# A change to a kernel

A Trainium2 kernel in raw Bass. Each change is traced through the code before it is run; then its result is given, and at the end why.

## The inputs

From the reference program:

~~~python
kernel_name = 'mk_xattn_ffn_d2_seqx_r4_06b957'
~~~

The reference program's inputs, by name, type and shape:

~~~text
x: float32 [4, 512, 512]
fside_BxS2xS2_0: float32 [4, 512, 512]
ctx_1024: float32 [4, 512, 256]
L0_ffn_lut: float32 [16]
L0_ffn_gate_idx: int32 [1376, 512]
L0_ffn_up_idx: int32 [1376, 512]
L0_ffn_down_idx: int32 [512, 1376]
L1_xattn_in_proj_w: float32 [512, 256]
L1_xattn_conv_w: float32 [512, 1, 4]
L1_xattn_conv_b: float32 [512]
L1_xattn_x_proj_w: float32 [48, 512]
L1_xattn_dt_proj_w: float32 [512, 16]
L1_xattn_dt_proj_b: float32 [512]
L1_xattn_A_log: float32 [512, 16]
L1_xattn_D: float32 [512]
L1_ffn_gate_w: float32 [512, 32]
L1_ffn_w_gate: float32 [32, 512, 192]
L1_ffn_w_up: float32 [32, 512, 192]
L1_ffn_w_down: float32 [32, 192, 512]
~~~

## The kernel

This version passes the check below. Parts that the changes do not touch are left out, as marked.

~~~python
import math
from contextlib import ExitStack
import concourse.bass as bass
from concourse import mybir
P = 128
F32 = mybir.dt.float32
F32R = mybir.dt.float32r
BF16 = mybir.dt.bfloat16
I32 = mybir.dt.int32
U32 = mybir.dt.uint32
ALU = mybir.AluOpType
ACT = mybir.ActivationFunctionType
AX_X = mybir.AxisListType.X
NB, S, D = 4, 512, 512
DC = D // P
TT = S // P
DM = 256
MC = DM // P
NST = 16
RANK = 16
XD = RANK + 2 * NST
INTER = 1376
CH = -(-INTER // P)
# ... lines 24 to 26 left out
PITCH = 560
NOBODY = 65536
class Link:
    def __init__(self, eng, sem, base=0):
        self.eng, self.sem, self.base, self.n = eng, sem, base, 0
    def __call__(self, ins):
        ins.then_inc(self.sem, 1)
        self.n += 1
        self.eng.wait_ge(self.sem, self.base + self.n)
START = 4
def need(eng, sem, n, more=0):
# ... lines 38 to 53 left out
def fill(eng, s, zero, i, n, filled):
    eng.dma_start(s["XG"][0:XROWS, :].rearrange("(p r) n -> p r n", p=P)[:, bass.ds(i, n), :],
                  zero[:, :].unsqueeze(1).to_broadcast([P, n, PITCH])).then_inc(filled, 16)
# ... lines 57 to 59 left out
GU = 256
PAIRS = 8
ROWS_H = P // 2
WHALVES = 2 * CH
SLOTS = PAIRS * WHALVES
# ... lines 65 to 70 stand in the diff
AFTER = ({"x_cols": 4, "w_cols": 4, "x_rows": 4, "w_rows": 4, "w_max": 0, "x_back": 3, "w_scale": 0, "w_back": 3,
# ... lines 72 to 110 left out
        return self.readers[self.first[n, stage] + pairs_of(n, stage) - 1][1]
# ... lines 112 to 123 stand in the diff
        eps = sb("eps_col", [P, 1], F32)
        power = sb("power", [P, TT], F32)
        half = sb("half", [P, DC], F32)
        zero = sb("zero", [P, TT], F32)
# ... lines 128 to 136 stand in the diff
        lutlo = sb("lutlo", [P, PAIRS], F32R)
# ... lines 138 to 170 stand in the diff
        nmr = sb("nmr", [P, TT], F32)
# ... lines 172 to 175 left out
        sc = sb("sc", [P, 2, DC], F32)
# ... lines 177 to 182 stand in the diff
        lut_in = sem("lut_in")
# ... lines 184 to 186 left out
        x_in = [sem(f"x_in{q}") for q in range(2)]
        w_in = sem("w_in")
        c_in = sem("c_in")
        pool_made = sem("pool_made")
        pool_link = sem("pool_link")
# ... lines 192 to 210 left out
        bc_out = sem("bc_out")
        u_out = sem("u_out")
        dt_out = sem("dt_out")
# ... lines 214 to 223 left out
        dg_ready = sem("dg_ready")
# ... lines 225 to 231 stand in the diff
            return Q[:, 2 * (use % 2):2 * (use % 2) + 2, :]
        def chunks(n):
            return DC if n % 2 == 0 else GU // P
# ... lines 235 to 238 left out
        def _(sp):
# ... lines 240 to 246 left out
            def store_w(h):
                i, k = divmod(h, 2)
                sp.wait_ge(evicted, 3 * h + 3)
                for q in range(2):
                    sp.dma_start(s["W"][i][k * ROWS_H:(k + 1) * ROWS_H, q * WCH:(q + 1) * WCH],
                                 wst[q * ROWS_H:(q + 1) * ROWS_H, h % 2, :, :].rearrange("p a n -> p (a n)").bitcast(F32)
                                 ).then_inc(w_out[h % 2], 16)
# ... lines 254 to 260 stand in the diff
                sp.dma_start(wt[:, :, :], d["fw"][b].rearrange("(t p) n -> p t n", p=P)).then_inc(w_in, 16)
            def load_c(b):
                if b > 0:
                    sp.wait_ge(pair_full, uses(2 * b - 1, "w_cols")[-1] + 1)
                sp.dma_start(ct[:, :, :], d["ctx"][b].rearrange("(t p) n -> p t n", p=P)).then_inc(c_in, 16)
            def load_ctx(b):
                if b > 0:
                    sp.wait_ge(in_ready, DC * b)
# ... lines 269 to 275 stand in the diff
            def store_dt(b):
                sp.wait_ge(du_ready, 2 * b + 2)
                sp.dma_start(s["DT"][b], v[:, :, :]).then_inc(dt_out, 16)
                sp.dma_start(s["DU"][b], w1[:, :, :]).then_inc(dt_out, 16)
            sp.dma_start(lut[:, :, :].rearrange("p j k -> p (j k)"), d["lut"].rearrange("(a n) -> a n", a=1).to_broadcast([P, 16])).then_inc(lut_in, 16)
            load_idx(0)
            load_x(0)
            load_w(0)
            load_idx(1)
# ... lines 285 to 293 stand in the diff
                    store_w(t // PAIRS - 1)
# ... lines 295 to 300 left out
                if o == 9 and b > 0 and b + 1 < NB:
                    load_x(b + 1)
                if po == 18 and pb + 1 < NB:
                    load_ctx(pb + 1)
                if po == 22 and pb < NB:
# ... lines 306 to 315 stand in the diff
            nc.gpsimd.memset(zeros[:, 0:D], 0.0).then_inc(pool_made, 1)
            nc.gpsimd.memset(zeros[:, D:D + 1].bitcast(I32), NOBODY).then_inc(pool_made, 1)
            nc.gpsimd.memset(zeros[:, D + 1:PITCH], 0.0).then_inc(pool_made, 1)
            nc.gpsimd.memset(ident[:, :], 0.0).then_inc(pool_made, 1)
            nc.gpsimd.memset(ident2[:, :], 0.0).then_inc(pool_made, 1)
            nc.gpsimd.iota(kcoli[:, :], pattern=[[2, PAIRS]], base=0, channel_multiplier=0).then_inc(pool_made, 1)
            pool.wait_ge(pool_made, 6)
            nc.gpsimd.affine_select(out=ident[:, :], in_=ident[:, :], compare_op=ALU.not_equal, fill=1.0, base=0,
                                    pattern=[[-1, P]], channel_multiplier=1).then_inc(pool_made, 1)
            nc.gpsimd.affine_select(out=ident2[:, :], in_=ident2[:, :], compare_op=ALU.not_equal, fill=1.0, base=0,
                                    pattern=[[-1, ROWS_H]], channel_multiplier=1).then_inc(pool_made, 1)
            pool.wait_ge(pool_made, 8)
            nc.gpsimd.affine_select(out=ident2[:, :], in_=ident2[:, :], compare_op=ALU.not_equal, fill=1.0, base=-ROWS_H,
                                    pattern=[[-1, ROWS_H]], channel_multiplier=1).then_inc(pool_made, 1)
            for m, x in ((ones, 1.0), (eps, EPS), (power, -0.5), (half, 0.5), (zero, 0.0), (magic, MAGIC), (away, -MAGIC),
                         (one, 1.0)):
                nc.gpsimd.memset(m[:, :], x).then_inc(pool_made, 1)
# ... lines 333 to 479 left out
        def _(act):
            act.dma_start(inT[:, :, :], d["inT"].rearrange("(k p) n -> p k n", p=P)).then_inc(small_in, 16)
# ... lines 482 to 486 left out
            act.wait_ge(pool_made, 17)
# ... lines 488 to 494 stand in the diff
                if h > 1:
                    act.wait_ge(w_out[h % 2], 32 * (h // 2))
                for n in range(3):
                    nc.scalar.activation(wst[:, h % 2, n, :], L[:, n, :], ACT.Copy).then_inc(evicted, 1)
# ... lines 499 to 507 left out
            def silu_of_conv(b, m):
                k = DC * b + m
                act.wait_ge(conv_ready, k + 1)
                if b > 0:
                    act.wait_ge(u_out, 16 * b)
# ... lines 513 to 576 left out
            def quantise(n, stage, q, r):
                W = chunks(n) * P
                per = 2 * D // W
                for i, use in enumerate(uses(n, stage)):
                    act.wait_ge(inv_ready, inv_count(n, q) - pairs_of(n, stage) + i + 1)
                    rows = pair(use).rearrange("p a n -> p (a n)")
                    for k in range(per):
                        t = per * i + k
                        last = nc.scalar.activation(r[:, t, 0:W], rows[:, k * W:(k + 1) * W], ACT.Identity,
                                                    bias=magic[:, :], scale=inv[:, q, t:t + 1])
                    last.then_inc(by["act"], 1)
            def whole(n, stage, xT):
                for i, use in enumerate(uses(n, stage)):
                    act.wait_ge(pair_full, use + 1)
                    nc.scalar.activation(xT[:, 2 * i:2 * i + 2, :], pair(use), ACT.Identity,
                                         bias=away[:, :]).then_inc(by["act"], 1)
            normalise(0)
            for n in range(LINEARS):
# ... lines 595 to 610 left out
                nc.scalar.activation(wscB[:, :], pair(use)[:, 0, :], ACT.Copy).then_inc(by["act"], 1)
                whole(n, "w_back", wqT)
                aside(after["w_back"])
                if lin == 0:
                    act.wait_ge(by["dve"], uses.read(n, "product"))
                    nc.scalar.activation(sg[:, :, :], h[:, :, 0:GU], ACT.Silu).then_inc(silu_ready, 1)
# ... lines 617 to 619 left out
            act.wait_ge(bc_out, 16 * NB)
        @block.vector
        def _(dve):
            link = Link(dve, dve_link)
            dve.wait_ge(pool_made, 17)
# ... lines 625 to 631 stand in the diff
                last.then_inc(var_ready, 1)
            def one_hot(t):
                h, j = divmod(t, PAIRS)
# ... lines 635 to 640 left out
            def other_taps(b, m):
# ... lines 642 to 649 left out
                nc.vector.scalar_tensor_tensor(out=cv[:, k % 2, 3:S], in0=J[:, 0:S - 3], scalar=convw[:, m, 0:1],
                                               in1=cv[:, k % 2, 3:S], op0=ALU.mult, op1=ALU.add).then_inc(conv_ready, 1)
# ... lines 652 to 721 left out
            for n in range(LINEARS):
# ... lines 723 to 745 left out
                for i, use in enumerate(uses(n, "product")):
                    dve.wait_ge(pair_full, use + 1)
                    for t in range(2):
                        last = nc.vector.scalar_tensor_tensor(out=h[:, 2 * i + t, :], in0=pair(use)[:, t, :],
                                                              scalar=xsc[:, 0, 2 * i + t:2 * i + t + 1], in1=wscB[:, :],
                                                              op0=ALU.mult, op1=ALU.mult)
                    last.then_inc(by["dve"], 1)
                dve.wait_ge(by["dve"], uses.read(n, "product"))
                if lin == 0:
                    aside(2)
                    dve.wait_ge(silu_ready, b + 1)
# ... lines 757 to 763 stand in the diff
UNITS = GROUPS * DC
HALF = S // 2
HT = TT // 2
HALVES = 2 * CH
# ... lines 768 to 773 left out
STBUF = 3
HBUF = 4
HN = NG // 2
E_N = 32
# ... lines 778 to 781 left out
CAP = 2 * (NB * S * TOP // E_N)
STRIDE = CAP + 4
# ... lines 784 to 787 left out
EW = DC * GUC
RW = EW + 2 * D
# ... lines 790 to 803 left out
FIRST_BYTE = 16512
LAST_BYTE = 229344
class Place:
    def __init__(self, nc, prefix, first, end):
        self.nc, self.prefix, self.at, self.end = nc, prefix, first, end
    def __call__(self, name, shape, dt):
        size = math.prod(shape[1:]) * (2 if dt == BF16 else 4)
        h = self.nc.alloc_sbuf_tensor_at(self.prefix + name, shape, dt, offset=self.at)
        self.at += -(-size // 32) * 32
        assert self.at <= self.end, (name, self.at, self.end)
        return h
# ... lines 815 to 820 left out
def downs_of_slot(g):
    l = g % UNITS
    if l == Z_SLOT - 1:
# ... lines 824 to 830 stand in the diff
        sems, over_sems = [], []
        def sem(name):
            sems.append(ctx.enter_context(nc.semaphore("late_" + name)))
            return sems[-1]
        def over_sem(name):
            over_sems.append(ctx.enter_context(nc.semaphore("over_" + name)))
            return over_sems[-1]
        ident_at = FIRST_BYTE
        state_at = ident_at + 2048
        weight_at = state_at + 94208
# ... lines 841 to 846 stand in the diff
# ... lines 847 to 850 left out
        stats = few("stats", [P, 3, TT, 6], F32)
# ... lines 852 to 859 stand in the diff
        st = sb("st", [P, STBUF, NG, S], F32)
        sb = Place(nc, "moe_", state_at, weight_at)
        XB = sb("XB", [P, TILES, PITCH], F32)
# ... lines 863 to 865 left out
        sb = Place(nc, "moe_", state_at + TILES * PITCH * 4, weight_at)
        rT = sb("rT", [P, 2, DC, S], F32)
        sb = Place(nc, "mix_", weight_at, half_at)
# ... lines 869 to 872 left out
        sb = Place(nc, "moe_", weight_at, half_at)
        whi = sb("whi", [P, 2, RW], F32R)
        wlo = sb("wlo", [P, 2, RW], F32R)
# ... lines 876 to 883 stand in the diff
        ha = sb("ha", [P, 2, HALF_U], F32)
        hc = sb("hc", [P, 2, HALF_U], F32)
# ... lines 886 to 892 stand in the diff
        alo = sb("alo", [P, 2, UNIT], F32R)
        chl = sb("chl", [P, 2, UNIT], F32R)
        sb = Place(nc, "moe_", small_at, small_at + 16384)
        onesb = sb("onesb", [P, P], BF16)
        tri = sb("tri", [P, P], BF16)
        last_rowi = sb("last_rowi", [P, E_N], I32)
        last_row = sb("last_row", [P, E_N], F32)
        gw = sb("gw", [P, DC, E_N], F32)
# ... lines 901 to 913 left out
        sb = Place(nc, "moe_", small_at + 16384, LAST_BYTE)
        ys = sb("ys", [P, YBUF, D], F32)
        sb = Place(nc, "moe_", state_at, state_at + TILES * PITCH * 4)
# ... lines 917 to 928 left out
        const_in = sem("const_in")
        pool_made = sem("pool_made")
        a_made = sem("a_made")
        x_in = [sem(f"x_in{i}") for i in range(2)]
        dt_du_in = [sem(f"dt_du_in{i}") for i in range(2)]
        u_in = [sem(f"u_in{i}") for i in range(2)]
        b_in = [sem(f"b_in{i}") for i in range(GROUPS)]
# ... lines 936 to 941 left out
        pool_link = sem("pool_link")
# ... lines 943 to 953 left out
        dbu_ready = sem("dbu_ready")
        scanned = sem("scanned")
        prod_ready = sem("prod_ready")
        unit_done = sem("unit_done")
# ... lines 958 to 964 left out
# ... lines 965 to 972 stand in the diff
# ... lines 973 to 1022 left out
        block = ctx.enter_context(nc.Block())
        part = [slice(0, EW // 2), slice(EW // 2, EW), slice(EW, RW)]
# ... lines 1025 to 1030 stand in the diff
            return len(range(q, n, YBUF)) - stored(q, n)
        def row_of(n):
            e, j = divmod(n, NT)
            return e * STRIDE + P * j, TILE_ROWS[j]
        def more_than_unit(eng):
            _, loaded = nc.values_load_multi_w_load_instructions(flag[0:1, bass.ds(0, 1), 0:1], engines=[eng.engine])
            return loaded[0].with_bounds(min_val=0, max_val=NB * S)
        def all_out(eng, n):
            for q in range(YBUF):
                if n <= LATE_TILES:
                    eng.wait_ge(y_stored[q], 16 * stored(q, n))
                elif added(q, n):
                    eng.wait_ge(y_added[q], 16 * added(q, n))
# ... lines 1044 to 1049 left out
        def _(sp):
            def load_column(b, c):
                k = DC * b + c
                n = k // 2
                if n > 0:
                    sp.wait_ge(da_ready, GROUPS * NG * (k - 1))
                sp.dma_start(dt[:, k % 2, :], s["DT"][b][:, c, :]).then_inc(dt_du_in[k % 2], 16)
                if n > 0:
                    sp.wait_ge(dbu_ready, GROUPS * (k - 1))
                sp.dma_start(du[:, k % 2, :], s["DU"][b][:, c, :]).then_inc(dt_du_in[k % 2], 16)
            def load_u(b, c):
                k = DC * b + c
                if k > 1:
                    sp.wait_ge(unit_done, GROUPS * (k - 1))
                sp.dma_start(u[:, k % 2, :], s["U"][b][:, c, :]).then_inc(u_in[k % 2], 16)
            def load_b(b, q):
                if b > 0:
                    sp.wait_ge(dbu_ready, UNITS * (b - 1) + GROUPS * (DC - 1) + q + 1)
                sp.dma_start(Bb[:, q, :, :], s["BC"][b][NG * q:NG * q + NG, :].unsqueeze(0).to_broadcast([P, NG, S])
                             ).then_inc(b_in[q], 16)
            def load_c(b, q):
                if b > 0:
                    sp.wait_ge(prod_ready, 2 * (UNITS * (b - 1) + GROUPS * (DC - 1) + q + 1))
                sp.dma_start(Cb[:, q, :, :],
                             s["BC"][b][NST + NG * q:NST + NG * q + NG, :].unsqueeze(0).to_broadcast([P, NG, S])
                             ).then_inc(c_in[q], 16)
# ... lines 1076 to 1081 stand in the diff
                    for q in range(2):
                        sp.wait_ge(w_out[q], 32 * (j + 1))
                if j >= UPBUF:
                    sp.wait_ge(gu_ready, 2 * (j - UPBUF) + 2)
                sp.dma_start(wup[:, j % UPBUF, :, :].bitcast(F32),
                             s["W"][j % CH].rearrange("p (v n) -> p v n", v=2)[:, :, 0:UPW]).then_inc(up_in[j % UPBUF], 16)
            def load_down(j):
                if j < CH:
                    for q in range(2):
                        sp.wait_ge(w_out[q], 32 * (j + 1))
                if j >= DNBUF:
                    sp.wait_ge(half_done, 2 * (j - DNBUF) + 2)
                sp.dma_start(wdn[:, j % DNBUF, :, :].bitcast(F32),
                             s["W"][j % CH].rearrange("p (v n) -> p v n", v=2)[:, :, UPW:WCH]).then_inc(dn_in[j % DNBUF], 16)
# ... lines 1096 to 1098 left out
            def store_xn(b):
                sp.wait_ge(norm_ready[2], TT * b + TT)
# ... lines 1101 to 1116 stand in the diff
            load_down(1)
            load_column(0, 1)
# ... lines 1119 to 1193 left out
            for b in range(NB - 1):
                sp.wait_ge(dbu_ready, ALL - NB + b + 2)
                sp.wait_ge(xn_out, 16 * b + 16)
# ... lines 1197 to 1203 stand in the diff
            sp.wait_ge(half_done, NB * HALVES)
# ... lines 1205 to 1236 left out
            sp.wait_ge(filled, 16 * (FILLS + 2))
            all_out(sp, NT * E_N)
            sp.wait_ge(late_added, 16 * LATE_TILES)
# ... lines 1240 to 1245 stand in the diff
            nc.gpsimd.memset(ident[:, :], 0.0).then_inc(pool_made, 1)
# ... lines 1247 to 1266 stand in the diff
                link(nc.gpsimd.tensor_tensor(rstd[:, w, :], rstd[:, w, :], power[:, :], ALU.pow))
                link(nc.gpsimd.tensor_tensor(nmr[:, w, :], mv[:, w, :, 0], rstd[:, w, :], ALU.mult))
                nc.gpsimd.tensor_tensor(nmr[:, w, :], zero[:, :], nmr[:, w, :], ALU.subtract).then_inc(rstd_ready[w], 1)
            def last_scale(w, p):
# ... lines 1271 to 1274 left out
                nc.gpsimd.tensor_tensor(nmr[:, w, own], nmr[:, w, own], rstd[:, w, own], ALU.mult).then_inc(rstd_ready[w], 1)
            def z_by_tanh(b, t):
                pool.wait_ge(tz_ready, TT * b + t + 1)
                tz = xt[:, b % 2, t, :]
# ... lines 1279 to 1290 stand in the diff
                                        oob_is_err=False).then_inc(sent[k], 16)
# ... lines 1292 to 1300 left out
            def add_result(e, j):
# ... lines 1302 to 1304 left out
                pool.indirect_dma_start(out=out_rows,
                                        out_offset=bass.IndirectOffsetOnAxis(ap=meta[0:rows, e % MBUF, j, 0:1].bitcast(U32), axis=0),
                                        in_=ys[0:rows, n % YBUF, :], in_offset=None, bounds_check=NB * S - 1,
                                        oob_is_err=False, compute_op=ALU.add).then_inc(y_added[n % YBUF], 16)
            def add_late(i):
# ... lines 1310 to 1314 left out
                pool.indirect_dma_start(out=s["LS"],
# ... lines 1316 to 1322 stand in the diff
                    scale_and_shift(0, b)
                if l == 3 and b > 0:
                    scale_and_shift(1, b - 1)
                if g < ALL - 1:
                    inputs_product(g + 1)
# ... lines 1328 to 1334 left out
            pool.wait_ge(prod_ready, 2 * ALL)
            nc.gpsimd.iota(XB[:, :, D:D + 1].bitcast(I32), pattern=[[P, TILES], [1, 1]], base=0,
                           channel_multiplier=1).then_inc(ids_made, 1)
            nc.gpsimd.memset(XB[:, :, D + META:PITCH], 0.0).then_inc(ids_made, 1)
# ... lines 1339 to 1381 left out
        def _(pe):
# ... lines 1383 to 1469 left out
            def choice_transposes(b, t):
# ... lines 1471 to 1482 left out
                    last = nc.tensor.transpose(stage[:, c * P:(c + 1) * P], XB[:, n, c * P:(c + 1) * P], ident[:, :])
# ... lines 1484 to 1490 stand in the diff
                if b > 1 and t == 0:
                    pe.wait_ge(yz_ready, NB)
                pe.wait_ge(rT_copied, TT * b + t + 1)
                for c in range(DC):
                    last = nc.tensor.matmul(choice_bank(b, 0, t, t + 1), rT[:, b % 2, c, t * P:(t + 1) * P], gw[:, c, :],
# ... lines 1496 to 1498 left out
            def transposes_and_logits(b):
                for t in range(TT + 1):
                    if t < TT:
                        choice_transposes(b, t)
                    if t > 0:
# ... lines 1504 to 1510 stand in the diff
                                     mask[:, i, :].unsqueeze(1).to_broadcast([P, TT, E_N]), start=(i == 0), stop=False)
                pe.wait_ge(mask_ready, b + 1)
                for t in range(TT - 1):
                    nc.tensor.matmul(choice_bank(b, 1, t + 1, TT), onesb[:, :],
                                     mask[:, b * TT + t, :].unsqueeze(1).to_broadcast([P, TT - 1 - t, E_N]),
# ... lines 1516 to 1589 left out
            def tile_down(e, j):
# ... lines 1591 to 1604 left out
                w1, w2 = slice(EW, EW + D), slice(EW + D, RW)
# ... lines 1606 to 1638 left out
            with pe.If(n > UNIT):
                pe.wait_ge(ys_ready, NT * E_N)
                with pe.Fori(0, E_N) as e:
                    for j in range(OVER_T):
# ... lines 1643 to 1658 left out
                        w1, w2 = slice(EW, EW + D), slice(EW + D, RW)
                        steps = [(ahi[:, 0, tok], whi[:, 0, w1]), (alo[:, 0, tok], whi[:, 0, w1]),
                                 (ahi[:, 0, tok], wlo[:, 0, w1]), (chl[:, 0, tok], whi[:, 0, w2]),
# ... lines 1662 to 1664 left out
                        last.then_inc(o_y, 1)
# ... lines 1666 to 1672 stand in the diff
            act.wait_ge(a_made, 2)
            def decay(step):
                g, n = divmod(step, NG)
                if g >= ALL:
# ... lines 1677 to 1683 stand in the diff
                nc.scalar.activation(dA, dt[:, k % 2, :], ACT.Exp, scale=A[:, c, m:m + 1]).then_inc(da_ready, 1)
# ... lines 1685 to 1697 left out
                                     scale=dskip[:, k % DC:k % DC + 1]).then_inc(ud_ready, 1)
# ... lines 1699 to 1704 stand in the diff
            def normalise(w, b, x, t):
# ... lines 1706 to 1717 left out
            def tanh_z(b, t):
                act.wait_ge(norm_ready[1], TT * b + t + 1)
                act.wait_ge(x2_ready, b + 1)
                nc.scalar.activation(xt[:, b % 2, t, :], xn[:, t, :], ACT.Tanh, scale=0.5).then_inc(tz_ready, 1)
# ... lines 1722 to 1925 left out
            with act.If(n > UNIT):
                all_out(act, NT * E_N)
                with act.Fori(0, E_N) as e:
# ... lines 1929 to 1931 left out
                    for j in range(OVER_T):
# ... lines 1933 to 1945 left out
                        nc.scalar.activation(ys[0:OVER_R, 0, :], YY[0:OVER_R, 0, :], ACT.Copy,
# ... lines 1947 to 1953 stand in the diff
                    last = nc.vector.bn_stats(stats[:, w, t, :], x[:, t, :])
                link(last)
            def aggregate(w):
                for t in range(TT):
                    last = nc.vector.bn_aggr(mv[:, w, t, :], stats[:, w, t, :])
                last.then_inc(var_ready[w], 1)
            def hidden(i):
# ... lines 1961 to 1963 left out
                nc.vector.scalar_tensor_tensor(out=hf[:, i % 2, :], in0=th[:, i % 2, :], scalar=0.5,
                                               in1=G[:, i % 2, 1, :], op0=ALU.mult, op1=ALU.mult).then_inc(h_ready, 1)
# ... lines 1966 to 1971 left out
            def scan(step):
                g, n = divmod(step, NG)
                if n == 0:
                    dve.wait_ge(dbu_ready, g + 1)
                dve.wait_ge(da_ready, step + 1)
                r = st[:, g % STBUF, n, :]
                nc.vector.tensor_tensor_scan(r, dA, r, 0.0, ALU.mult, ALU.add).then_inc(scanned, 1)
            def products(g, part):
                b, l = divmod(g, UNITS)
                own = slice(part * HN, (part + 1) * HN)
                r = st[:, g % STBUF, own, :]
                dve.wait_ge(c_in[l % GROUPS], 16 * b + 16)
                dve.wait_ge(scanned, NG * g + HN * (part + 1))
                nc.vector.tensor_tensor(r, r, Cb[:, l % GROUPS, own, :], ALU.mult).then_inc(prod_ready, 1)
# ... lines 1986 to 1991 stand in the diff
# ... lines 1992 to 2003 left out
            def last_moments(w, tiles):
# ... lines 2005 to 2008 left out
                nc.vector.tensor_scalar(nmr[:, w, own], mv[:, w, own, 0], -1.0, None, ALU.mult).then_inc(var_ready[w], 1)
# ... lines 2010 to 2105 left out
            def times_up(e, h, which):
# ... lines 2107 to 2112 left out
                nc.vector.tensor_tensor(t[own, h, :], t[own, h, :], Dp[up, m % 4, 0:HALF_U], ALU.mult).then_inc(e_h_ready, 1)
# ... lines 2114 to 2121 left out
            for g in range(ALL):
                b, l = divmod(g, UNITS)
                formed = halves_of_slot(g - 1)
                scan(NG * g)
# ... lines 2126 to 2132 stand in the diff
                    residual(b - 1, 1)
# ... lines 2134 to 2136 left out
                scan(NG * g + 1)
# ... lines 2138 to 2176 left out
                products(g, 1)
# ... lines 2178 to 2184 stand in the diff
            last_residual(1)
# ... lines 2186 to 2243 left out
            with dve.If(n > UNIT):
                with dve.Fori(0, E_N) as e:
                    need(dve, o_whi, e, 1)
                    nc.vector.tensor_tensor(wlo[:, 0, :], raw[:, 0, :], whi[:, 0, :].bitcast(F32), ALU.subtract).then_inc(o_wlo, 1)
                    for j in range(OVER_T):
# ... lines 2249 to 2254 left out
                        nc.vector.tensor_tensor(hc[0:F2, 0, 0:OVER_R], hc[0:F2, 0, 0:OVER_R], Dp[F2:P, 2, 0:OVER_R],
                                                ALU.mult).then_inc(o_h, 1)
# ... lines 2257 to 2261 left out
def build(nc, d, out, stage=None):
    s = {
        "W": nc.dram_tensor("w_halves", [CH, P, 2 * WCH], F32).ap(),
        "BC": nc.dram_tensor("bc_rows", [NB, 2 * NST, S], F32).ap(),
        "U": nc.dram_tensor("u_store", [NB, P, DC, S], F32).ap(),
        "DT": nc.dram_tensor("dt_store", [NB, P, DC, S], F32).ap(),
        "DU": nc.dram_tensor("du_store", [NB, P, DC, S], F32).ap(),
        "X1": nc.dram_tensor("x1_store", [NB, S, D], F32).ap(),
        "XN": nc.dram_tensor("xn_store", [NB, S, D], F32).ap(),
        "XG": nc.dram_tensor("x_by_expert", [XROWS + P, PITCH], F32).ap(),
        "LS": nc.dram_tensor("late_sum", [NB * S, D], F32).ap(),
    }
# ... lines 2274 to 2281 stand in the diff
    idx = np.zeros((CH, P, WCH), np.int32)
    for j in range(CH):
# ... lines 2284 to 2322 left out
~~~

## The check

Each version is built for the chip and then run in the instruction-level simulator with its race detector on. The run must end, and the outputs must be finite and agree with the reference within bounds. A version can fail by a data race, a semaphore race, a deadlock, NaN or inf, wrong values, a read of memory that it has not written, or a refusal by the build. The simulator fills memory that was never written with NaN and refuses most reads of bytes that still belong to an earlier tile.

## Change 1, to the kernel above

~~~diff
--- before.py
+++ after.py
@@ -65,6 +65,13 @@
 OH = 6
 AHEAD = 4
 FILLS_AT = range(4, 4 + 9 * 18, 9)
+AHEAD_AT = 170
+AHEAD_LOADS = 7
+STATE_AT = 18560
+HALF_AT = 157824
+DT_AT = 166016
+Y_AT = 186496
+XT_AT = 202880
 STAGES = ("x_cols", "w_cols", "x_rows", "w_rows", "w_max", "x_back", "w_scale", "w_back", "product")
 READER = {"x_cols": "act", "w_cols": "act", "x_rows": "act", "w_rows": "act", "w_max": "dve", "x_back": "act",
           "w_scale": "act", "w_back": "act", "product": "dve"}
@@ -112,12 +119,11 @@
 def batch_at(t, at):
     b, o = divmod(t - at, TURN)
     return b if o == 0 and 0 <= b < NB else -1
-def front_block(nc, d, s, filled, w_out):
+def front_block(nc, d, s, filled, w_out, x1_out, ahead_in, ahead):
     with ExitStack() as ctx:
-        def sb(name, shape, dt):
-            return ctx.enter_context(nc.sbuf_tensor("front_" + name, shape, dt))
         def sem(name):
             return ctx.enter_context(nc.semaphore("front_" + name))
+        sb = Place(nc, "front_", FIRST_BYTE, STATE_AT)
         ident = sb("ident", [P, P], F32)
         ident2 = sb("ident2", [P, ROWS_H], F32)
         ones = sb("ones", [P, P], F32)
@@ -128,9 +134,15 @@
         magic = sb("magic_col", [P, 1], F32)
         away = sb("minus_magic_col", [P, 1], F32)
         one = sb("one_col", [P, 1], F32)
-        zeros = sb("zeros", [P, PITCH], F32)
         kcoli = sb("kcoli", [P, PAIRS], I32)
         kcol = sb("kcol", [P, PAIRS], F32)
+        sb = Place(nc, "front_", STATE_AT, STATE_AT + 32768)
+        v = sb("v_all", [P, DC, S], F32)
+        e = sb("e_all", [P, DC, S], F32)
+        w1 = sb("w1_all", [P, DC, S], F32)
+        u = sb("u_all", [P, DC, S], F32)
+        sb = Place(nc, "front_", STATE_AT + 32768, HALF_AT)
+        zeros = sb("zeros", [P, PITCH], F32)
         lut = sb("lut", [P, PAIRS, 2], F32)
         lutc = sb("lutc", [P, PAIRS], F32)
         luthi = sb("luthi", [P, PAIRS], F32R)
@@ -138,33 +150,19 @@
         pick = sb("pick", [P, PAIRS, 2, ROWS_H], F32R)
         idx = sb("idx", [P, 2, WCH], I32)
         oh = sb("oh", [P, OH, WCH], F32R)
-        wst = sb("wst", [P, 2, 3, S], F32R)
-        ctxT = sb("ctxT", [P, MC, S], F32)
-        inT = sb("inT", [P, MC, D], F32)
         convw = sb("convw", [P, DC, 4], F32)
         cv = sb("cv", [P, 2, S], F32)
         xpT = sb("xpT", [P, DC, XD], F32)
         dpT = sb("dpT", [RANK, D], F32)
         convb = sb("convb", [P, DC], F32)
         dtb = sb("dtb", [P, DC], F32)
-        u = sb("u_all", [P, DC, S], F32)
         xd = sb("xd", [XD, S], F32)
-        v = sb("v_all", [P, DC, S], F32)
-        e = sb("e_all", [P, DC, S], F32)
-        w1 = sb("w1_all", [P, DC, S], F32)
-        xt = sb("xt", [P, 2, TT, D], F32)
+        xt0 = sb("xt0", [P, TT, D], F32)
         wt = sb("wt", [P, TT, D], F32)
         ct = sb("ct", [P, TT, GU], F32)
         xn = sb("xn", [P, TT, D], F32)
-        sg = sb("sg", [P, TT, GU], F32)
-        xsT = sb("xsT", [P, DC, S], F32)
-        wsT = sb("wsT", [P, DC, S], F32)
-        rw = sb("rw", [P, TT, D], F32)
         xqT = sb("xqT", [P, DC, S], BF16)
         wqT = sb("wqT", [P, DC, S], BF16)
-        dg = sb("dg", [P, DC, P], F32)
-        wscB = sb("wscB", [P, S], F32)
-        rx, h = xn, wsT
         stats = sb("stats", [P, TT, 6], F32)
         mv = sb("mv", [P, TT, 2], F32)
         rstd = sb("rstd", [P, TT], F32)
@@ -177,6 +175,24 @@
         xm = sb("xm", [P, 2, TT], F32)
         xsc = sb("xsc", [P, 2, TT], F32)
         inv = sb("inv", [P, 2, TT], F32)
+        sb = Place(nc, "front_", HALF_AT, DT_AT)
+        xsT = sb("xsT", [P, DC, S], F32)
+        sb = Place(nc, "front_", DT_AT, DT_AT + 8192)
+        ctxT = sb("ctxT", [P, MC, S], F32)
+        inT = sb("inT", [P, MC, D], F32)
+        sb = Place(nc, "front_", DT_AT + 8192, Y_AT)
+        sg = sb("sg", [P, TT, GU], F32)
+        rw = sb("rw", [P, TT, D], F32)
+        sb = Place(nc, "front_", Y_AT, XT_AT)
+        wst = sb("wst", [P, 2, 3, S], F32R)
+        dg = sb("dg", [P, DC, P], F32)
+        wscB = sb("wscB", [P, S], F32)
+        sb = Place(nc, "front_", XT_AT + 8192, LAST_BYTE)
+        wsT = sb("wsT", [P, DC, S], F32)
+        xt1 = sb("xt1", [P, TT, D], F32)
+        xt = (xt0, xt1)
+        rx, h = xn, wsT
+        Bb, dt, du, xt_mix = ahead
         L = ctx.enter_context(nc.psum_tensor("front_L", [P, 3, S], F32))
         J = ctx.enter_context(nc.psum_tensor("front_J", [P, S], F32))
         Q = ctx.enter_context(nc.psum_tensor("front_Q", [P, 4, S], F32))
@@ -225,7 +241,6 @@
         silu_ready = sem("silu_ready")
         a_ready = sem("a_ready")
         x1_ready = sem("x1_ready")
-        x1_out = sem("x1_out")
         uses = PairUses()
         block = ctx.enter_context(nc.Block())
         def pair(use):
@@ -254,7 +269,7 @@
             def load_x(b):
                 if b > 1:
                     sp.wait_ge(x1_out, 16 * (b - 1))
-                sp.dma_start(xt[:, b % 2, :, :], d["x"][b].rearrange("(t p) n -> p t n", p=P)).then_inc(x_in[b % 2], 16)
+                sp.dma_start(xt[b % 2][:, :, :], d["x"][b].rearrange("(t p) n -> p t n", p=P)).then_inc(x_in[b % 2], 16)
             def load_w(b):
                 if b > 0:
                     sp.wait_ge(pair_full, uses(2 * b - 2, "w_cols")[-1] + 1)
@@ -269,7 +284,7 @@
                 sp.dma_start(ctxT[:, :, :], d["ctxT"][b].rearrange("(k p) n -> p k n", p=P)).then_inc(ctx_in, 16)
             def store_x1(b):
                 sp.wait_ge(x1_ready, b + 1)
-                sp.dma_start(s["X1"][b].rearrange("(t p) n -> p t n", p=P), xt[:, b % 2, :, :]).then_inc(x1_out, 16)
+                sp.dma_start(s["X1"][b].rearrange("(t p) n -> p t n", p=P), xt[b % 2][:, :, :]).then_inc(x1_out, 16)
             def store_u(b):
                 sp.wait_ge(u_ready, DC * b + DC)
                 sp.dma_start(s["U"][b], u[:, :, :]).then_inc(u_out, 16)
@@ -285,9 +300,21 @@
             load_ctx(0)
             load_c(0)
             load_x(1)
+            def load_ahead():
+                sp.wait_ge(bc_out, 16 * NB)
+                sp.wait_ge(u_out, 16 * NB)
+                sp.wait_ge(dt_out, 32 * NB)
+                sp.dma_start(dt[:, 0, :], s["DT"][0][:, 0, :]).then_inc(ahead_in, 16)
+                sp.dma_start(du[:, 0, :], s["DU"][0][:, 0, :]).then_inc(ahead_in, 16)
+                for q in range(GROUPS):
+                    sp.dma_start(Bb[:, q, :, :], s["BC"][0][NG * q:NG * q + NG, :].unsqueeze(0).to_broadcast([P, NG, S])
+                                 ).then_inc(ahead_in, 16)
+                sp.dma_start(xt_mix[:, 0, :, :], s["X1"][0].rearrange("(t p) n -> p t n", p=P)).then_inc(ahead_in, 16)
             for t in range(SLOTS + 8):
                 b, o = divmod(t, PER_BATCH)
                 pb, po = divmod(t, TURN)
+                if t == AHEAD_AT:
+                    load_ahead()
                 if t % PAIRS == 1 and 1 < t // PAIRS + 1 < WHALVES:
                     load_idx(t // PAIRS + 1)
                 if t % PAIRS == 2 and 0 < t // PAIRS <= WHALVES:
@@ -306,10 +333,6 @@
                     store_u(pb)
                 if po == 0 and 0 < pb <= NB:
                     store_dt(pb - 1)
-            sp.wait_ge(bc_out, 16 * NB)
-            sp.wait_ge(u_out, 16 * NB)
-            sp.wait_ge(dt_out, 32 * NB)
-            sp.wait_ge(x1_out, 16 * NB)
             sp.wait_ge(filled, 16 * (FILLS + 2))
         @block.gpsimd
         def _(pool):
@@ -488,7 +511,7 @@
             def normalise(b):
                 act.wait_ge(rstd_ready, b + 1)
                 for t in range(TT):
-                    nc.scalar.activation(xn[:, t, :], xt[:, b % 2, t, :], ACT.Identity, bias=nmr[:, t:t + 1],
+                    nc.scalar.activation(xn[:, t, :], xt[b % 2][:, t, :], ACT.Identity, bias=nmr[:, t:t + 1],
                                          scale=rstd[:, t:t + 1]).then_inc(xn_ready, 1)
             def evict(h):
                 act.wait_ge(slot_done, PAIRS * h + PAIRS)
@@ -625,7 +648,7 @@
             def moments(b):
                 dve.wait_ge(x_in[b % 2], 16 * (b // 2) + 16)
                 for t in range(TT):
-                    last = nc.vector.bn_stats(stats[:, t, :], xt[:, b % 2, t, :])
+                    last = nc.vector.bn_stats(stats[:, t, :], xt[b % 2][:, t, :])
                 link(last)
                 for t in range(TT):
                     last = nc.vector.bn_aggr(mv[:, t, :], stats[:, t, :])
@@ -757,7 +780,7 @@
                     nc.vector.tensor_tensor(sg[:, :, :], sg[:, :, :], h[:, :, GU:2 * GU], ALU.mult).then_inc(a_ready, 1)
                     aside(after["product"] - 2)
                 else:
-                    nc.vector.tensor_tensor(xt[:, b % 2, :, :], xt[:, b % 2, :, :], h[:, :, :], ALU.add).then_inc(x1_ready, 1)
+                    nc.vector.tensor_tensor(xt[b % 2][:, :, :], xt[b % 2][:, :, :], h[:, :, :], ALU.add).then_inc(x1_ready, 1)
                     aside(after["product"])
 NG = 4
 GROUPS = NST // NG
@@ -824,7 +847,7 @@
         return []
     early = halves_of_slot(g - 3) if l == Z_SLOT else []
     return early + halves_of_slot(g - 2)
-def mix_and_experts_block(nc, d, s, out, filled, w_out):
+def mix_and_experts_block(nc, d, s, out, filled, w_out, x1_out, ahead_in, ahead):
     ALL = NB * UNITS
     assert sum(len(halves_of_slot(g)) for g in range(ALL)) == NB * HALVES
     with ExitStack() as ctx:
@@ -841,6 +864,7 @@
         half_at = weight_at + 45056
         row_at = half_at + 20480
         small_at = row_at + 16384
+        assert (state_at, half_at, half_at + 8192, row_at + 8192, row_at + 24576) == (STATE_AT, HALF_AT, DT_AT, Y_AT, XT_AT)
         few = Place(nc, "mix_", ident_at, state_at)
         ident = few("ident", [P, P], F32)
         eps = few("eps_col", [P, 1], F32)
@@ -852,8 +876,8 @@
         mv = few("mv", [P, 3, TT, 2], F32)
         rstd = few("rstd", [P, 3, TT], F32)
         nmr = few("nmr", [P, 3, TT], F32)
-        sb = Place(nc, "mix_", state_at, weight_at)
-        Bb = sb("Bb", [P, GROUPS, NG, S], F32)
+        Bb, dt, du, xt = ahead
+        sb = Place(nc, "mix_", state_at + 32768, weight_at)
         Cb = sb("Cb", [P, GROUPS, NG, S], F32)
         th = sb("th", [P, 2, HALF], F32)
         hf = sb("hf", [P, 2, HALF], F32)
@@ -876,8 +900,7 @@
         sb = Place(nc, "mix_", half_at, row_at)
         hhi = sb("hhi", [P, HBUF, HALF], F32R)
         hlo = sb("hlo", [P, HBUF, HALF], F32R)
-        dt = sb("dt", [P, 2, S], F32)
-        du = sb("du", [P, 2, S], F32)
+        sb = Place(nc, "mix_", half_at + 16384, row_at)
         u = sb("u", [P, 2, S], F32)
         sb = Place(nc, "moe_", half_at, row_at)
         rows_in = sb("xt", [P, RING, D], F32)
@@ -886,7 +909,7 @@
         sb = Place(nc, "mix_", row_at, LAST_BYTE)
         xn = sb("xn", [P, TT, D], F32)
         y = sb("y", [P, 2, TT, D], F32)
-        xt = sb("xt", [P, 2, TT, D], F32)
+        sb = Place(nc, "mix_", row_at + 40960, LAST_BYTE)
         x2 = sb("x2", [P, TT, D], F32)
         sb = Place(nc, "moe_", row_at, small_at)
         ahi = sb("ahi", [P, 2, UNIT], F32R)
@@ -965,8 +988,6 @@
         x3_ready = sem("x3_ready")
         x3_out = sem("x3_out")
         xn_out = sem("xn_out")
-        g_in = sem("g_in")
-        made = sem("made")
         ids_made = sem("ids_made")
         xb_in = [sem(f"xb_in{b}") for b in range(NB - 1)]
         rT_ready = sem("rT_ready")
@@ -1025,6 +1046,11 @@
         out_rows = out.rearrange("b s n -> (b s) n")
         LATE_TILES = NT * DEFER
         MERGE = DEFER + 1 + -(-LATE_TILES // LATE_PER)
+        def wait_column(eng, k):
+            if k == 0:
+                eng.wait_ge(ahead_in, 16 * AHEAD_LOADS)
+            else:
+                eng.wait_ge(dt_du_in[k % 2], 32 * (k // 2) + 32 * (k % 2))
         def stored(q, n):
             return len(range(q, min(n, LATE_TILES), YBUF))
         def added(q, n):
@@ -1076,6 +1102,7 @@
             def load_x(b):
                 if b > 1:
                     sp.wait_ge(x3_ready, b - 1)
+                sp.wait_ge(x1_out, 16 * b + 16)
                 sp.dma_start(xt[:, b % 2, :, :], s["X1"][b].rearrange("(t p) n -> p t n", p=P)).then_inc(x_in[b % 2], 16)
             def load_up(j):
                 if j < CH:
@@ -1101,16 +1128,11 @@
                 sp.dma_start(s["XN"][b].rearrange("(t p) n -> p t n", p=P), x2[:, :, :]).then_inc(xn_out, 16)
             sp.dma_start(A[:, :, :], d["alog"]).then_inc(const_in, 16)
             sp.dma_start(dskip[:, :], d["dskip"]).then_inc(const_in, 16)
-            load_column(0, 0)
-            load_b(0, 0)
             load_c(0, 0)
-            load_x(0)
-            load_b(0, 1)
             load_c(0, 1)
             load_up(0)
             load_down(0)
             for q in (2, 3):
-                load_b(0, q)
                 load_c(0, q)
             load_u(0, 0)
             load_up(1)
@@ -1197,7 +1219,7 @@
                 sp.dma_start(XB[:, b * TT:(b + 1) * TT, 0:D], s["XN"][b].rearrange("(t p) n -> p t n", p=P)
                              ).then_inc(xb_in[b], 16)
             sp.wait_ge(x3_ready, NB - 1)
-            sp.dma_start(gw[:, :, :], d["gw"].rearrange("(c p) e -> p c e", p=P)).then_inc(g_in, 16)
+            sp.dma_start(gw[:, :, :], d["gw"].rearrange("(c p) e -> p c e", p=P)).then_inc(const_in, 16)
             load_raw(0)
             load_raw(1)
             store_x3(NB - 1)
@@ -1240,6 +1262,22 @@
             sp.wait_ge(merged, 16)
         @block.gpsimd
         def _(pool):
+            link = Link(pool, pool_link)
+            def inputs_product(g):
+                b, l = divmod(g, UNITS)
+                c, q = divmod(l, GROUPS)
+                k = DC * b + c
+                wait_column(pool, k)
+                if b > 0:
+                    pool.wait_ge(b_in[q], 16 * b)
+                if g >= STBUF:
+                    pool.wait_ge(unit_done, g - STBUF + 1)
+                if g >= 2:
+                    pool.wait_ge(prod_ready, 2 * (g - 1))
+                nc.gpsimd.tensor_tensor(st[:, g % STBUF, :, :], Bb[:, q, :, :],
+                                        du[:, k % 2, :].unsqueeze(1).to_broadcast([P, NG, S]),
+                                        ALU.mult).then_inc(dbu_ready, 1)
+            inputs_product(0)
             nc.gpsimd.memset(eps[:, :], EPS).then_inc(pool_made, 1)
             nc.gpsimd.memset(power[:, :], -0.5).then_inc(pool_made, 1)
             nc.gpsimd.memset(zero[:, :], 0.0).then_inc(pool_made, 1)
@@ -1247,20 +1285,6 @@
             pool.wait_ge(pool_made, 4)
             nc.gpsimd.affine_select(out=ident[:, :], in_=ident[:, :], compare_op=ALU.not_equal, fill=1.0, base=0,
                                     pattern=[[-1, P]], channel_multiplier=1).then_inc(pool_made, 1)
-            link = Link(pool, pool_link)
-            def inputs_product(g):
-                b, l = divmod(g, UNITS)
-                c, q = divmod(l, GROUPS)
-                k = DC * b + c
-                pool.wait_ge(dt_du_in[k % 2], 32 * (k // 2) + 32)
-                pool.wait_ge(b_in[q], 16 * b + 16)
-                if g >= STBUF:
-                    pool.wait_ge(unit_done, g - STBUF + 1)
-                if g >= 2:
-                    pool.wait_ge(prod_ready, 2 * (g - 1))
-                nc.gpsimd.tensor_tensor(st[:, g % STBUF, :, :], Bb[:, q, :, :],
-                                        du[:, k % 2, :].unsqueeze(1).to_broadcast([P, NG, S]),
-                                        ALU.mult).then_inc(dbu_ready, 1)
             def scale_and_shift(w, n):
                 pool.wait_ge(var_ready[w], n + 1)
                 link(nc.gpsimd.tensor_tensor(rstd[:, w, :], mv[:, w, :, 1], eps[:, :].to_broadcast([P, TT]), ALU.add))
@@ -1279,12 +1303,12 @@
                 nc.gpsimd.tensor_tensor(tz, tz, xn[:, t, :], ALU.mult).then_inc(zz_ready, 1)
             def constants():
                 pool.wait_ge(x3_ready, NB - 1)
-                nc.gpsimd.memset(onesb[:, :], 1.0).then_inc(made, 1)
-                nc.gpsimd.memset(tri[:, :], 1.0).then_inc(made, 1)
-                nc.gpsimd.iota(last_rowi[:, :], pattern=[[STRIDE, E_N]], base=0, channel_multiplier=0).then_inc(made, 1)
-                pool.wait_ge(made, 3)
+                nc.gpsimd.memset(onesb[:, :], 1.0).then_inc(pool_made, 1)
+                nc.gpsimd.memset(tri[:, :], 1.0).then_inc(pool_made, 1)
+                nc.gpsimd.iota(last_rowi[:, :], pattern=[[STRIDE, E_N]], base=0, channel_multiplier=0).then_inc(pool_made, 1)
+                pool.wait_ge(pool_made, 8)
                 nc.gpsimd.affine_select(out=tri[:, :], in_=tri[:, :], compare_op=ALU.is_gt, fill=0.0, base=0,
-                                        pattern=[[1, P]], channel_multiplier=-1).then_inc(made, 1)
+                                        pattern=[[1, P]], channel_multiplier=-1).then_inc(pool_made, 1)
             def send(i, k):
                 pool.indirect_dma_start(out=s["XG"], out_offset=bass.IndirectOffsetOnAxis(ap=where[:, i, k:k + 1], axis=0),
                                         in_=XB[:, i, :], in_offset=None, bounds_check=XROWS - 1,
@@ -1316,7 +1340,6 @@
                                         out_offset=bass.IndirectOffsetOnAxis(ap=late_id[0:rows, q, 0:1].bitcast(U32), axis=0),
                                         in_=yl[0:rows, q, :], in_offset=None, bounds_check=NB * S - 1,
                                         oob_is_err=False, compute_op=ALU.add).then_inc(late_added, 16)
-            inputs_product(0)
             for g in range(ALL):
                 b, l = divmod(g, UNITS)
                 if l == 1:
@@ -1484,7 +1507,7 @@
                 last.then_inc(rT_ready, 1)
             def logits(b, t):
                 if b + t == 0:
-                    pe.wait_ge(g_in, 16)
+                    pe.wait_ge(const_in, 48)
                     pe.wait_ge(scanned, NG * ALL)
                 if b == 1 and t == 0:
                     pe.wait_ge(y_copied, NB * DC)
@@ -1504,7 +1527,7 @@
                         logits(b, t - 1)
             def ranks(b):
                 if b == 0:
-                    pe.wait_ge(made, 4)
+                    pe.wait_ge(pool_made, 9)
                 pe.wait_ge(shifted, b + 1)
                 for i in range(b * TT):
                     nc.tensor.matmul(choice_bank(b, 1, 0, TT), onesb[:, :],
@@ -1666,7 +1689,6 @@
         @block.scalar
         def _(act):
             act.wait_ge(const_in, 32)
-            act.wait_ge(pool_made, 5)
             nc.scalar.activation(A[:, :, :], A[:, :, :], ACT.Exp).then_inc(a_made, 1)
             act.wait_ge(a_made, 1)
             nc.scalar.mul(A[:, :, :], A[:, :, :], -1.0).then_inc(a_made, 1)
@@ -1677,7 +1699,7 @@
                     return
                 k, q = divmod(g, GROUPS)
                 if q == 0 and n == 0:
-                    act.wait_ge(dt_du_in[k % 2], 32 * (k // 2) + 32)
+                    wait_column(act, k)
                 if step > 0:
                     act.wait_ge(scanned, step)
                 c, m = k % DC, NG * q + n
@@ -1699,6 +1721,9 @@
             def copy_y(k):
                 b, c = divmod(k, DC)
                 act.wait_ge(unit_done, GROUPS * k + GROUPS)
+                if b == 0:
+                    for q in range(2):
+                        act.wait_ge(w_out[q], 32 * CH)
                 if b > 1:
                     act.wait_ge(x3_ready, b - 1)
                 nc.scalar.activation(y[:, (b + 1) % 2, :, c * P:(c + 1) * P], Y, ACT.Copy).then_inc(y_copied, 1)
@@ -1947,7 +1972,6 @@
                                              scale=over_meta[0:OVER_R, 2:3]).then_inc(o_ys, 1)
         @block.vector
         def _(dve):
-            dve.wait_ge(pool_made, 5)
             link = Link(dve, dve_link)
             def moments(w, x, ts):
                 for t in ts:
@@ -1986,6 +2010,8 @@
             def residual(b, t):
                 if t == 0:
                     dve.wait_ge(half_done, HALVES * b + HALVES)
+                    if b == 0:
+                        dve.wait_ge(x1_out, 16 * NB)
                     if b > 0:
                         dve.wait_ge(xn_out, 16 * b)
                 last = nc.vector.tensor_tensor(x2[:, t, :], xt[:, b % 2, t, :], Dp[:, t, :], ALU.add)
@@ -2126,7 +2152,10 @@
                 for i in formed[:1]:
                     hidden(i)
                 if l == 0:
-                    dve.wait_ge(x_in[b % 2], 16 * (b // 2) + 16)
+                    if b == 0:
+                        dve.wait_ge(ahead_in, 16 * AHEAD_LOADS)
+                    else:
+                        dve.wait_ge(x_in[b % 2], 16 * (b // 2) + 16 * (b % 2))
                     moments(0, xt[:, b % 2, :, :], (0, 1))
                 if l == 2 and b > 0:
                     residual(b - 1, 0)
@@ -2178,7 +2207,7 @@
             for i in halves_of_slot(ALL - 1):
                 hidden(i)
                 low_half(i)
-            dve.wait_ge(made, 4)
+            dve.wait_ge(pool_made, 9)
             link(nc.vector.tensor_copy(last_row[:, :], last_rowi[:, :]))
             link(nc.vector.tensor_scalar(last_row[:, :], last_row[:, :], -1.0, AWAY, ALU.mult, ALU.add))
             last_residual(0)
@@ -2274,8 +2303,14 @@
     with ExitStack() as whole:
         filled = whole.enter_context(nc.semaphore("rows_filled"))
         w_out = [whole.enter_context(nc.semaphore(f"w_out{q}")) for q in range(2)]
-        front_block(nc, d, s, filled, w_out)
-        mix_and_experts_block(nc, d, s, out, filled, w_out)
+        x1_out = whole.enter_context(nc.semaphore("x1_out"))
+        ahead_in = whole.enter_context(nc.semaphore("ahead_in"))
+        ahead = (Place(nc, "mix_", STATE_AT, STATE_AT + 32768)("Bb", [P, GROUPS, NG, S], F32),
+                 Place(nc, "mix_", DT_AT, DT_AT + 4096)("dt", [P, 2, S], F32),
+                 Place(nc, "mix_", DT_AT + 4096, DT_AT + 8192)("du", [P, 2, S], F32),
+                 Place(nc, "mix_", XT_AT, XT_AT + 16384)("xt", [P, 2, TT, D], F32))
+        front_block(nc, d, s, filled, w_out, x1_out, ahead_in, ahead)
+        mix_and_experts_block(nc, d, s, out, filled, w_out, x1_out, ahead_in, ahead)
 def lay_out(inputs):
     import numpy as np
     g = {k: np.asarray(v) for k, v in inputs.items()}
~~~

### Trace

1. Hunks in order.
- Constants: `AHEAD_AT`, `AHEAD_LOADS` and fixed byte addresses.
- `front_block` takes `x1_out, ahead_in, ahead`. Its tiles move from `nc.sbuf_tensor` to `Place` zones, and `xt` splits into `xt0` and `xt1`.
- `x1_out` becomes shared.
- SP: `load_ahead` (7 DMAs) at t=170, and four end waits removed.
- The mix block takes `Bb, dt, du, xt` from `ahead`.
- `g_in` folds into `const_in`, and `made` folds into `pool_made`.
- `wait_column` gets new counts.
- Mix `load_x` waits on `x1_out`, and the batch 0 loads of column 0, B and x go.
- `inputs_product(0)` moves first on Pool, with `b_in` counts one lower.
- ACT and DVE lose `pool_made, 5`. `copy_y` gains `w_out` waits and `residual` gains an `x1_out` wait.
- `x_in` counts change. `build` makes the shared tiles.

2. Zone arithmetic. `state_at` = 16512+2048 = 18560, `weight_at` = 112768, `half_at` = 157824, `row_at` = 178304. The new assert gives 166016, 186496 and 202880, equal to the constants. The state zone holds Bb 32768, Cb 32768, th 2048, hf 2048 and st 24576, which is 94208 exactly. It fits.

3. Front zone space. 51328 to 157824 is 106496 bytes. zeros 2240, lut 64, lutc, luthi and lutlo 96, pick 4096. `WCH` is 3*512 = 1536 from `store_w`, so idx is 12288 and oh 36864. convw 64, cv 4096, xpT 768, dpT 2048, convb and dtb 64, xd 2048 bring the running sum to 64736. Then xt0 8192 (72928), wt 8192, ct 4096, xn 8192, xqT and wqT 8192 reach 101600. The statistics are mostly 32 bytes each; some lines are left out, but 4896 bytes remain. The printed part fits. The first zone sums to about 1568 of 2048, and the last ends at 227456, under 229344.

4. `load_ahead` destinations, written while the front still runs.
- Bb covers v, e, w1, u. u is stored (`u_out` 64), v and w1 are stored (`dt_out` 128), and PE's reads of u feed the BC rows (`bc_out` 64). e is an input on the way to v by its role; its lines are left out.
- dt slot 0 covers half of ctxT, and du slot 0 covers half of inT. Their matmuls feed the convolution and so u.
- xt slot 0 is 202880..211072, where the front puts nothing, because its next zone starts at `XT_AT + 8192`.
The three waits cover these.

5. Sources of `load_ahead`. DT, DU and BC are complete by the same waits. X1[0] needs `x1_out` 16; SP passed that in `load_x(2)`, which waits `16 * (b - 1)` = 16. Ordered on the issuing engine. The count is dt, du, four Bb and xt: 7, so the wait of 112 is a full total.

6. Does SP block itself at t=170? `store_dt(3)` comes at t = 4*TURN and must lie before 170; TURN's line is left out. If PER_BATCH is 176/4 = 44, TURN is evidently another number. ACT's last evictions need `w_out[h % 2]` at `32 * (h // 2)`: h=21 needs halves up to 19, stored at t=162, and idx 21 is loaded at t=161. So delaying `store_w(20)` starves nobody. No cycle in printed lines.

7. New counts.
- `wait_column`: k=1 waits 32 on slot 1; k=2 waits 32 on slot 0, whose first load is now k=2; k=3 waits 64.
- `b_in`: b=1 waits 16, the first remaining load.
- `x_in`: b=1 waits 16, b=2 waits 16, b=3 waits 32.
All equal the full totals of loads issued.

8. Merged semaphores. `pool_made` reaches 5, then 8 after three writes, then 9; Pool waits 8, and PE and DVE wait 9. `const_in` reaches 32, then 48, and the gw load follows `x3_ready` 3, which lies behind ACT's wait of 32. Clean. Removing `pool_made, 5` from ACT and DVE: the printed readers of eps, power and zero are on Pool, and PE's waits before ident are left out. No printed reader is exposed.

9. Stores that may outlive the front block. The end no longer waits `x1_out, 16 * NB`. Which tiles can still be read by DMA?
- wst, by `store_w`: its bytes 186496..198784 become y. The first y writer, `copy_y(0)`, waits 32*11 = 352 on both `w_out`, and 11 halves of 32 each make 352. Closed.
- xt1, by `store_x1(3)`: 219264..227456 is exactly x2, at `row_at + 40960`. `residual(0, 0)` waits `x1_out` 64 before the first write. Closed.
- zeros: SP still waits `filled`. Closed.

10. xt0 is left, read by `store_x1(2)`, since `xt[b % 2]` is xt0 for b=2. Its address is 51328+64736 = 116064, ending at 124256. That lies inside the mix zone `weight_at`..`half_at` (112768..157824). What waits for `x1_out` 48 before that zone is written? The printed SP waits in the front are 16 for `load_x(2)` and 32 for `load_x(3)`. `load_ahead` waits none. Mix `load_x(0)` is gone, and `load_x(1)` would wait 32.

11. First writers there: `load_up(0)` and `load_down(0)` near the start of mix SP, then `load_up(1)` and `load_down(1)`. `load_up(0)` waits only `w_out[q]` 32, and j >= UPBUF does not hold. W rows are 2*1536 and the down part is 512 wide to match D, so UPW is 1024 and one wup slot is 2*1024*4 = 8192. If wup stands first in the left-out placement, slot 0 is 112768..120960 and meets xt0 from 116064. xt0 covers offsets 3296..11488 of the 45056-byte zone.

12. Does queue order close it? Both DMAs go out from SP. The Trainium skill's DMA page says completion is not FIFO per issuing engine and that the ordering available is the completion semaphore. Later completions waited for (u_out, dt_out, ahead_in) belong to other DMAs, and ahead_in is not waited for on SP in printed lines. The block end orders engines; the printed lines show no wait there for this store. In time the store is probably tens of slots old, so values should survive, but nothing printed orders it.

13. Is the other `x1_out` wait at risk from mixed increments? Stores 2 and 3 may both fly. Mix `load_x(2)` waits 48, but first `x3_ready` 1, which lies behind `residual(0)` and its 64. `load_x(1)` waits 32, already passed. No semaphore race.

14. Weighing. Counts, sums and the shared-tile overlays hold. The open point is xt0: the read by `store_x1(2)` against the first later write of its bytes, whose only former order was the removed `sp.wait_ge(x1_out, 16 * NB)`. The two new waits cover y and x2 but come too late for that zone. The forecast is a data race. The remaining doubt is the left-out weight placement and whether a hidden line orders that store.

Verdict before the run: it fails with a data race (chance of passing: 42 in 100).

### Result

The version passed the check. It also gave the right result on a Trainium2 chip.

## Why change 1 passed

A near version failed with a data race:

~~~text
RaceCondition: Single-core race (core 0)
READ(moe_tri_3856) without proper synchronization with prior op WRITE(moe_tri_3856) which is Pool instruction #173, but this READ is only synchronized with Pool instructions through #172.
Prior Instruction I-5650 :  PL Memset out=[dt.bfloat16@moe_tri_3856_set:[[128, 128], [1, 128]]] mode=Const constant=16256  update:S[late_pool_made]+=6
Current Instruction I-5653 :  PL TensorScalarAffineSelect out=[dt.bfloat16@moe_tri_3856_set:[[128, 128], [1, 128]]] in=[R[Pool_zero], dt.bfloat16@moe_tri_3856_set:[[128, 128], [1, 128]]] base=0 pattern=[[1, 128]] channel_multiplier=-1 compare_op=AluOpType.is_gt fill_value=nan  update:S[late_pool_made]+=6
~~~

From that version to this one:

~~~diff
--- before.py
+++ after.py
@@ -1304,10 +1304,10 @@
             def constants():
                 pool.wait_ge(x3_ready, NB - 1)
-                nc.gpsimd.memset(onesb[:, :], 1.0).then_inc(pool_made, 6)
-                nc.gpsimd.memset(tri[:, :], 1.0).then_inc(pool_made, 6)
-                nc.gpsimd.iota(last_rowi[:, :], pattern=[[STRIDE, E_N]], base=0, channel_multiplier=0).then_inc(pool_made, 6)
+                nc.gpsimd.memset(onesb[:, :], 1.0).then_inc(pool_made, 1)
+                nc.gpsimd.memset(tri[:, :], 1.0).then_inc(pool_made, 1)
+                nc.gpsimd.iota(last_rowi[:, :], pattern=[[STRIDE, E_N]], base=0, channel_multiplier=0).then_inc(pool_made, 1)
                 pool.wait_ge(pool_made, 8)
                 nc.gpsimd.affine_select(out=tri[:, :], in_=tri[:, :], compare_op=ALU.is_gt, fill=0.0, base=0,
-                                        pattern=[[1, P]], channel_multiplier=-1).then_inc(pool_made, 6)
+                                        pattern=[[1, P]], channel_multiplier=-1).then_inc(pool_made, 1)
             def send(i, k):
                 pool.indirect_dma_start(out=s["XG"], out_offset=bass.IndirectOffsetOnAxis(ap=where[:, i, k:k + 1], axis=0),
~~~

The count that could most easily break is the merged `pool_made`. Five prologue increments stand when `constants()` starts. Three increments of 1 (`onesb`, `tri`, `last_rowi`) bring it to 8, so `pool.wait_ge(pool_made, 8)` needs all three, and the `affine_select` makes 9, the value PE and DVE wait for.

In the near version the step is 6. The first memset gives 11, so the wait passes before `tri` is written. That is the message's pair: I-5650 writes `moe_tri_3856`, and I-5653 reads it synchronized only through Pool instruction #172, one short of #173. The rule is from the code: a wait covers a producer only if its value cannot be reached without it. DVE's wait for 9 would no longer need the iota of `last_rowi` either.

The blamed xt0 overlap passed. Likely protection: `sp.wait_ge(dt_out, 32 * NB)` in `load_ahead` precedes the block end, which orders engines. The DMA page says a later descriptor's completion in one engine's queue means earlier ones have finished reading. Both stores lead with 128 partitions, so both use all 16 engines. The simulator's own reason is not printed.

The trace in hindsight. Step 12 went wrong: "Later completions waited for (u_out, dt_out, ahead_in) belong to other DMAs". The quoted words are true, but the conclusion drawn from them is too strong: the page's line that completion is not FIFO per issuing engine is about unfinished writes and about a later DMA on fewer engines, while `store_x1(2)` only reads SBUF and the `dt_out` stores use all 16 engines too. The same page guarantees that earlier reads are finished once a later descriptor in that engine's queue completes. `load_ahead` waits for all 128 of `dt_out`, so the store's read of xt0 is done if `store_x1(2)` was issued before `store_dt(3)`. That issue place is not printed, so this closure is likely rather than proved.

Step 14 repeated the error by calling the removed `x1_out` wait the only former order. The address sum of step 10 recounts correctly: xt0 at 116064 to 124256. Step 8 counted `pool_made` rightly and so closed the place where the near version fails, and steps 7 and 9 hold.

To carry over. When two semaphores are merged, recount each wait from the inherited value with the exact increments. When a store's completion wait is removed, ask whether the later access threatens its read or its write, since the DMA page says that when a later descriptor in one engine's queue completes, an earlier one has finished reading but not necessarily writing.
